# A change to a kernel

A Trainium2 kernel in raw Bass. Each change is traced through the code before it is run; then its result is given, and at the end why.

## The kernel

This version passes the check below. Parts that the changes do not touch are left out, as marked.

~~~python
from contextlib import ExitStack
import numpy as np
import concourse.bass as bass
from concourse import mybir
F32 = mybir.dt.float32
BF16 = mybir.dt.bfloat16
ALU = mybir.AluOpType
ACT = mybir.ActivationFunctionType
AX = mybir.AxisListType
P = 128
EPS = 1e-5
LOG = "natural_log"
LOG_EXP = "natural_log_exp_and_others"
def build(nc, a, out):
    B, S, DM = a["x"].shape
    TOK = B * S
    TILES = TOK // P
    DI = a["w_z"].shape[1]
    H2 = DI // P
    NG = DI // 64
    NSP = 8
    PAIRS = B // 2
    N = 2 * S
    CH = N // P
# ... lines 25 to 30 left out
    with ExitStack() as top:
        def sb(name, shape, dt=F32, ctx=top):
            return ctx.enter_context(nc.sbuf_tensor(name, shape, dt))
        def sem(name, ctx=top):
            return ctx.enter_context(nc.semaphore(name))
        X = sb("X", [P, TILES, DM])
# ... lines 37 to 39 left out
        lnv = sb("lnv", [P, TILES])
        rstd = sb("rstd", [P, TILES])
        eps = sb("eps", [P, 1])
        xhT = sb("xhT", [P, B, S + 2])
        O = xhT[:, :, 0:S].rearrange("p b (c d) -> p b c d", d=DM)
        x_back = [sem(f"x_back{i}") for i in range(2)]
        mamba(nc, a, X, xhT, O, ident, stats, mv, lnv, rstd, eps, x_v, bc_rows, x_back,
              dict(B=B, S=S, DM=DM, TILES=TILES, DI=DI, H2=H2, NG=NG, NSP=NSP, PAIRS=PAIRS, N=N,
                   CH=CH, STEPS=STEPS, ITEMS=ITEMS, SPI=SPI))
        experts(nc, a, X, O, xhT, ident, eps, out_v, x_back, dict(B=B, S=S, DM=DM, TILES=TILES))
def mamba(nc, a, X, xhT, O, ident, stats, mv, lnv, rstd, eps, x_v, bc_rows, x_back, k):
    B, S, DM, TILES, DI, H2, NG = (k[n] for n in ("B", "S", "DM", "TILES", "DI", "H2", "NG"))
    NSP, PAIRS, N, CH, STEPS, ITEMS, SPI = (
# ... lines 53 to 56 left out
    with ExitStack() as ctx:
        def sb(name, shape, dt=F32):
            return ctx.enter_context(nc.sbuf_tensor(name, shape, dt))
        def sem(name):
            return ctx.enter_context(nc.semaphore(name))
# ... lines 62 to 85 left out
        yp = ctx.enter_context(nc.psum_tensor("yp", [P, N], F32))
# ... lines 87 to 114 left out
        ln_ready = sem("ln_ready")
# ... lines 116 to 144 left out
        before = BEFORE.index
# ... lines 146 to 160 left out
        ON_POOL = (1, 4, 7, 10, 13)
# ... lines 162 to 183 left out
        def _(pe):
# ... lines 185 to 275 left out
            def body(n, par, uses, first, last):
                for s in range(STEPS):
                    if s == 3 and not last:
                        softplus(n + 1)
                    no = place(n, s)
                    if s == OUT:
                        if not first:
                            output(n - 1, 1 - par, no)
                    elif s in (CONV0, CONV1):
                        if not is_at(n, PAIRS - 2, PAIRS - 1):
                            project(s, n + 2, par, no)
                    elif not last:
                        project(s, n + 1, 1 - par, no)
                    if s:
                        sums(n, par, s - 1)
                    elif not first:
                        sums(n - 1, 1 - par, STEPS - 1)
# ... lines 293 to 296 left out
        def _(act):
# ... lines 298 to 302 left out
            def decays(n, par, uses, first, last, i):
# ... lines 304 to 318 left out
                for s in range(SPI):
                    col = (2 * h + g) * NSP + s0 + s
                    ins = nc.scalar.activation(factors[:, s, :].rearrange("p (b t) -> p b t", b=2)[:, :, 1:S], src[:, :, 1:S],
# ... lines 322 to 356 left out
            def inverse(part, t0, t1):
                act.wait_ge(mv_ready, t1)
                nc.scalar.activation(lnv[:, t0:t1], mv[:, t0:t1, 1], ACT.Ln, bias=eps[:, 0:1]).then_inc(ln_ready, 1)
                act.wait_ge(ln_ready, part + 1)
                nc.scalar.activation(rstd[:, t0:t1], lnv[:, t0:t1], ACT.Exp, scale=-0.5).then_inc(rstd_ready, 1)
# ... lines 362 to 398 left out
            def body(n, par, uses, first, last):
                nxt = uses + par if not isinstance(n, int) else (n + 1) // 2
                for s in range(STEPS):
                    for i in (2 * s, 2 * s + 1):
                        decays(n, par, uses, first, last, i)
                        if i == 6 and not last:
                            log(n + 1)
                    no = place(n, s - 1)
                    if s == 0:
                        if last:
                            act.wait_ge(mp_free, 8 * n + 6)
                            nc.scalar.activation(uz[:, par, 0:2, :], uz[:, par, 0:2, :], ACT.Silu).then_inc(silu_done, 1)
                        else:
                            evacuate(CONV1, n + 1, 1 - par, 8 if first else 8 * n + 7)
                            act.wait_ge(mp_free, 9 if first else 8 * n + 8)
                            nc.scalar.activation(uz[:, par, :, :], uz[:, par, :, :], ACT.Silu).then_inc(silu_done, 1)
                        nc.scalar.preload_act_table_set(LOG_EXP)
                    elif s == OUT + 1:
                        if not first:
                            evacuate(OUT, n - 1, 1 - par, no)
                        if not last:
                            softplus(n + 1)
                    elif s == CONV0 + 1:
                        if not is_at(n, PAIRS - 2, PAIRS - 1):
                            evacuate(CONV0, n + 2, par, no)
                    elif last:
                        pass
                    elif s == BC + 1:
                        parts(n + 1, 1 - par, nxt, no)
                    else:
                        if s == DELTA0 + 1:
                            act.wait_ge(dup_in[par][1], 64 * uses + 64)
                        evacuate(s - 1, n + 1, 1 - par, no)
                        if s == DELTA1 + 1:
                            negative_exp(n + 1, no)
# ... lines 434 to 437 left out
        def _(pool):
# ... lines 439 to 452 left out
            def body(n, par, uses, first, last):
                for i in range(ITEMS):
                    h, s0, g = item(i)
                    if i in (0, 8):
                        pool.wait_ge(dup_in[par][h], 64 * uses + 64)
                    if i == 0:
                        pool.wait_ge(b_in[par], 32 * uses + 32)
                    if i % 2 == 0 and not (first and i < RING):
                        pool.wait_ge(sum_done, STEPS * n + (i - RING) // 2 + 1)
                    nc.gpsimd.tensor_tensor(states[:, i % RING], b_dup[:, par, s0:s0 + SPI, :],
                                            dup[:, par, 1, h, g, :].unsqueeze(1).broadcast_to([P, SPI, N]),
                                            ALU.mult).then_inc(dbu_ready, 1)
                    if on_pool((i - LAG) % ITEMS):
                        if i >= LAG:
                            times_c(n, par, uses, i - LAG)
                        elif not first:
                            times_c(n - 1, 1 - par, 0, i - LAG + ITEMS)
# ... lines 470 to 474 left out
        def _(dve):
# ... lines 476 to 498 left out
            def norm(q):
                for n in range(QP * q, QP * q + QP):
                    if n >= 4:
                        dve.wait_ge(tp_ready, n - 3)
                    for c in range(CH):
                        t = CH * n + c
                        nc.vector.tensor_scalar(xh[:, n % 4, c, :], X[:, t, :], mv[:, t, 0:1], rstd[:, t:t + 1],
                                                ALU.subtract, ALU.mult).then_inc(xh_ready, 1)
# ... lines 507 to 532 left out
            def body(n, par, uses, first, last):
                for i in range(ITEMS):
                    ring, factors = states[:, i % RING], da[:, BUFFER[i]]
                    dve.wait_ge(da_ready, ITEMS * n + i + 1)
                    dve.wait_ge(dbu_ready, ITEMS * n + i + 1)
                    to = ring if on_pool(i) else factors
                    nc.vector.tensor_tensor_scan(to.rearrange("p s t -> p (s t)"), factors.rearrange("p s t -> p (s t)"),
                                                 ring.rearrange("p s t -> p (s t)"),
                                                 0.0, ALU.mult, ALU.add).then_inc(scan_done, 1)
                    if i == 0 and not first:
                        times_c(n - 1, 1 - par, ITEMS - 1)
                    if i in (1, 6):
                        dve.wait_ge(c_in[par][i // 6], 32 * uses + 32)
                    if i and not on_pool(i - 1):
                        times_c(n, par, i - 1)
                    if i == 3 and not first:
                        gate(n - 1, 1 - par, 1)
                    if i == 6 and not last:
                        lost(n + 1)
                    if i == 9 and not last:
                        inputs(n + 1, 1 - par)
                    if i == 11:
                        gate(n, par, 0)
# ... lines 556 to 560 left out
        def _(sp):
# ... lines 562 to 605 left out
            for i in range(2):
                half = slice(i * TILES // 2, (i + 1) * TILES // 2)
                sp.wait_ge(hc_dve, DVE_C * (PAIRS - 1 + i))
                sp.wait_ge(hc_pool, POOL_C * (PAIRS - 1 + i))
                sp.dma_start(X[:, half, :], x_v[:, half, :]).then_inc(x_back[i], 16)
def experts(nc, a, X, O, xhT, ident, eps, out_v, x_back, k):
    B, S, DM, TILES = (k[n] for n in ("B", "S", "DM", "TILES"))
    E, F = a["wgT"].shape[1:]
    CAP = int(S * 2.0 / E)
    FH = F // P
    PAIRS, N, CH = B // 2, 2 * S, 2 * S // P
    GB = P // E
    GROUPS = B // GB
    SLOTS = E * CAP
    EG = SLOTS // P
    Y = O
    with ExitStack() as ctx:
        def sb(name, shape, dt=F32, c=ctx):
            return c.enter_context(nc.sbuf_tensor(name, shape, dt))
        def ps(name, shape, c):
            return c.enter_context(nc.psum_tensor(name, shape, F32))
        def sems(c, *names):
            return [c.enter_context(nc.semaphore(n)) for n in names]
# ... lines 629 to 637 left out
        row_t = sb("row_t", [P, S])
# ... lines 639 to 645 left out
        with ExitStack() as c:
            G4 = 4
            GP, GT = PAIRS // G4, TILES // G4
            st = sb("st", [P, TILES, 6], c=c)
            mvo = sb("mvo", [P, TILES, 2], c=c)
            part = sb("part", [P, 2, TILES], c=c)
# ... lines 652 to 659 left out
            tp, lp, yp = ps("tp3", [P, N], c), ps("lp3", [P, N], c), ps("yp3", [P, N], c)
# ... lines 661 to 682 left out
            gp_ready, gl_ready, up_ready, hs_ready, yp_ready, yp_free = sems(
# ... lines 684 to 691 left out
            def _(sp):
                for tile, name in ((gate_wT, "gate_wT"), (wsgT, "wsgT"), (wsuT, "wsuT"), (wsdT, "wsdT")):
                    sp.dma_start(tile[:], a[name]).then_inc(wf_loaded, 16)
            @block.gpsimd
            def _(pool):
# ... lines 697 to 701 left out
                nc.gpsimd.affine_select(out=mask_b[:], in_=mask_b[:], compare_op=ALU.is_ge, fill=0.0, base=0,
                                        pattern=[[-E, GB]], channel_multiplier=1).then_inc(masks_ready, 1)
                pool.wait_ge(masks_ready, 1)
                nc.gpsimd.affine_select(out=mask_b[:], in_=mask_b[:], compare_op=ALU.is_ge, fill=0.0, base=E - 1,
                                        pattern=[[E, GB]], channel_multiplier=-1).then_inc(masks_ready, 1)
# ... lines 707 to 711 left out
                for half in range(2):
                    pool.wait_ge(x_back[half], 16)
                    with pool.Fori(half * PAIRS // 2, (half + 1) * PAIRS // 2) as n:
                        pool.wait_ge(on_ready, CH * n + CH)
                        gx = X[:, bass.ds(CH * n, CH), :].rearrange("p (b c) d -> p b c d", c=2)
                        nc.gpsimd.tensor_tensor(gx, gx, O[:, bass.ds(2 * n, 2)], ALU.add).then_inc(x_ready, 1)
                for g in range(GROUPS):
                    pool.wait_ge(found, GROUPS * (CAP // 8 - 1) + g + 1)
                    nc.gpsimd.tensor_tensor(w_x[:, g].rearrange("p (e c) -> p e c", e=E), me,
                                            best[:, g].unsqueeze(1).broadcast_to([P, E, CAP]), ALU.mult).then_inc(w_expanded, 1)
            @block.scalar
            def _(act):
                def inverse(g, mvt, r, l, ready, l_ready, r_ready):
                    nc.scalar.preload_act_table_set(LOG_EXP)
                    act.wait_ge(ready, 2 * g + 2)
                    nc.scalar.activation(lno[:, l, bass.ds(g * GT, GT)], mvt[:, bass.ds(g * GT, GT), 1], ACT.Ln,
                                         scale=1.0 / P, bias=eps[:, 0:1]).then_inc(l_ready, 1)
                    act.wait_ge(l_ready, g + 1)
                    nc.scalar.activation(r[:, bass.ds(g * GT, GT)], lno[:, l, bass.ds(g * GT, GT)], ACT.Exp,
                                         scale=-0.5).then_inc(r_ready, 1)
# ... lines 732 to 735 left out
                def turned(n, i):
# ... lines 737 to 739 left out
                    nc.scalar.activation(hT[:, i, :], tp[:], ACT.Copy).then_inc(hT_ready, 1)
# ... lines 741 to 746 left out
                def evacuate(n):
                    act.wait_ge(yp_ready, n + 1)
                    nc.scalar.activation(Y[:, bass.ds(2 * n, 2)], yp[:].rearrange("p (b c d) -> p b c d", b=2, d=DM),
                                         ACT.Copy).then_inc(yp_free, 1)
                def body(g):
                    for i in range(GP):
                        n = GP * g + i
                        gelus(n)
                        if i == 1:
                            inverse_o(g + 1)
                        if i < 3:
                            turned(n + 1, i + 1)
                            evacuate(n)
                        else:
                            inverse_x(g + 1)
                            evacuate(n)
                            turned(n + 1, 0)
# ... lines 764 to 771 left out
                nc.scalar.activation(L[:], L[:], ACT.Exp).then_inc(exp_done, 1)
# ... lines 773 to 778 left out
            def _(dve):
                def statistics(g, which, source, s_ready, mvt, m_ready):
                    for t in range(GT * g, GT * g + GT):
                        nc.vector.bn_stats(st[:, t, :], source(t)).then_inc(s_ready, 1)
                    dve.wait_ge(s_ready, GT * g + GT)
                    gs = bass.ds(g * GT, GT)
                    s_ap, d_ap = part[:, 0, gs], part[:, 1, gs]
                    nc.vector.tensor_tensor(s_ap, st[:, gs, 1], st[:, gs, 4], ALU.add).then_inc(comb_ready, 1)
                    nc.vector.tensor_tensor(d_ap, st[:, gs, 1], st[:, gs, 4], ALU.subtract).then_inc(comb_ready, 1)
                    nc.vector.tensor_tensor(mvt[:, gs, 1], st[:, gs, 2], st[:, gs, 5], ALU.add).then_inc(comb_ready, 1)
                    dve.wait_ge(comb_ready, 8 * g + 4 * which + 3)
                    nc.vector.tensor_scalar(mvt[:, gs, 0], s_ap, 0.5, None, ALU.mult).then_inc(m_ready, 1)
                    nc.vector.scalar_tensor_tensor(d_ap, d_ap, P / 4, d_ap, ALU.mult, ALU.mult).then_inc(comb_ready, 1)
                    dve.wait_ge(comb_ready, 8 * g + 4 * which + 4)
                    nc.vector.tensor_tensor(mvt[:, gs, 1], mvt[:, gs, 1], d_ap, ALU.add).then_inc(m_ready, 1)
# ... lines 794 to 804 left out
                def norm(n, par):
                    if not is_at(n, 0, 1):
                        dve.wait_ge(tp_ready, n - 1)
                    for i in range(CH):
                        ins = normed(dve, xf[:, par, i, :], CH * n + i)
                    ins.then_inc(xf_ready, 1)
# ... lines 811 to 814 left out
                def products(n):
                    if not is_at(n, 0):
                        dve.wait_ge(yp_ready, n)
                    for h in range(FH):
                        dve.wait_ge(up_ready, FH * n + h + 1)
                        dve.wait_ge(gl_ready, FH * n + h + 1)
                        nc.vector.tensor_tensor(hs[:, h], gl[:, h], up[:, h], ALU.mult).then_inc(hs_ready, 1)
                def body(g):
                    for i in range(GP):
                        n, par = GP * g + i, i % 2
                        take_logits(n)
                        products(n)
                        if i < 2:
                            norm(n + 2, par)
                        if i == 0:
                            statistics_o(g + 1)
                        elif i == 1:
                            norm_o(g + 1)
                        elif i == 2:
                            statistics_x(g + 1)
                        else:
                            dve.wait_ge(rx_ready, g + 2)
                            norm(n + 1, 1 - par)
                            norm(n + 2, par)
                statistics_o(0)
                dve.wait_ge(iota_ready, 2)
                nc.vector.tensor_copy(row_t[:], i_t[:]).then_inc(copied, 1)
                nc.vector.tensor_copy(col_t[:], i_p[:]).then_inc(copied, 1)
                norm_o(0)
                dve.wait_ge(masks_ready, 2 + GB)
                nc.vector.tensor_copy(pick_b[:], mask_b[:].unsqueeze(2).broadcast_to([P, GB, P])).then_inc(copied, 1)
# ... lines 846 to 858 left out
                nc.vector.tensor_reduce(top[:], L[:], AX.X, ALU.max).then_inc(soft, 1)
                dve.wait_ge(soft, 1)
                nc.vector.tensor_tensor(L[:], L[:], top[:].unsqueeze(2).broadcast_to(wide), ALU.subtract).then_inc(soft, 1)
                products(LAST[0])
                dve.wait_ge(exp_done, 1)
                nc.vector.tensor_reduce(den[:], L[:], AX.X, ALU.add).then_inc(soft, 1)
# ... lines 865 to 869 left out
                for h in range(2):
                    nc.vector.tensor_tensor(scores[:, h], lv[:, h], dv[:, h].unsqueeze(2).broadcast_to([P, B, E]),
                                            ALU.mult).then_inc(sc_ready, 1)
# ... lines 873 to 891 left out
                for g in range(GROUPS):
                    nc.vector.tensor_tensor(idx_x[:, g].rearrange("p (e c) -> p e c", e=E), me,
                                            best_f[:, g].unsqueeze(1).broadcast_to([P, E, CAP]), ALU.mult).then_inc(expanded, 1)
# ... lines 895 to 900 left out
            def _(pe):
                def turn(n, par):
# ... lines 903 to 905 left out
                    for i in range(CH):
                        mm = nc.tensor.transpose(tp[:, i * P:(i + 1) * P], xf[:, par, i, :], ident[:])
                    mm.then_inc(tp_ready, 1)
                def logits(n, k):
# ... lines 910 to 912 left out
                    for i in range(CH):
                        mm = nc.tensor.matmul(lp[:, i * E:(i + 1) * E], hT[:, k, i * P:(i + 1) * P], gate_wT[:],
                                              start=True, stop=True)
                    mm.then_inc(lp_ready, 1)
# ... lines 917 to 925 left out
                def down(n):
# ... lines 927 to 929 left out
                    for i in range(CH):
                        for h in range(FH):
                            mm = nc.tensor.matmul(yp[:, i * DM:(i + 1) * DM], hs[:, h, i * P:(i + 1) * P], wsdT[:, h, :],
                                                  start=(h == 0), stop=(h == FH - 1))
                    mm.then_inc(yp_ready, 1)
                def body(g):
                    for k in range(GP):
                        n, par = GP * g + k, k % 2
                        logits(n, k)
                        gate_up(n, k)
                        if k < 3:
                            turn(n + 1, 1 - par)
                        down(n)
                        if k == 3:
                            turn(n + 1, 1 - par)
# ... lines 945 to 955 left out
                for g in range(GROUPS):
                    for h in range(2):
                        mm = nc.tensor.transpose(sp_t[g][:, h * P:(h + 1) * P],
                                                 scores[:, h, g * GB:(g + 1) * GB, :].rearrange("p b e -> p (b e)"), ident[:])
                    mm.then_inc(turned_s, 1)
# ... lines 961 to 964 left out
                for g in range(GROUPS):
                    for w, (x, mask, ready) in enumerate(((idx_x, pick_b[:, :, 0], expanded), (w_x, mask_b[:], w_expanded))):
                        pe.wait_ge(ready, g + 1)
                        for e in range(EG):
                            mm = nc.tensor.matmul(sl[:, g, w, e, :], x[:, g, e * P:(e + 1) * P], mask, start=True, stop=True)
                mm.then_inc(sl_ready, 1)
        XG = sb("XG", [P, E, B, CAP])
# ... lines 972 to 974 left out
        def load_weights(sp, n, par):
            for tile, name in zip(weights, ("wgT", "wuT", "wdT")):
                sp.dma_start(tile[:, par], a[name][:, bass.ds(n, 1)]).then_inc(w_in[par], 16)
# ... lines 978 to 981 left out
        scatter(nc, X, Y, [first_out[:, 0]] + [XO[:, g] for g in range(EG - 1)], row_t, slot_i, slot_w, eps, out_v, k)
def by_two(eng, count, body, tail=1):
    body(0, 0)
    with eng.Fori(0, (count - tail) // 2) as j:
        body(2 * j + 1, 1)
        body(2 * j + 2, 0)
    for n in range(count - tail, count):
        body(n, n % 2)
def is_at(n, *values):
    return isinstance(n, int) and n in values
def gather(nc, XG, normed, idx_x, pick_b, col_t, load_weights, k):
    E, B, CAP = XG.shape[1:]
    SLOTS, GB, DM = E * CAP, pick_b.shape[1], k["DM"]
    with ExitStack() as c:
        def sb(name, shape, dt=F32):
            return c.enter_context(nc.sbuf_tensor(name, shape, dt))
        xt = sb("xt", [P, B, 2, DM])
        x_hi, x_lo = sb("x_hi", [P, B, 2, DM], BF16), sb("x_lo", [P, 2, 2, 2, DM], BF16)
        ib = sb("ib", [P, 2, SLOTS], BF16)
        hot = sb("hot", [P, 2, 2, SLOTS], BF16)
        ip = c.enter_context(nc.psum_tensor("ip", [P, 2, SLOTS], F32))
        xp = c.enter_context(nc.psum_tensor("xp", [P, 2, SLOTS], F32))
        ip_ready, ib_ready, hot_ready, xt_ready, hi_ready, rest_ready, mid_ready, low_ready, xp_ready, xp_free = [
            c.enter_context(nc.semaphore(n + "_g")) for n in (
                "ip_ready", "ib_ready", "hot_ready", "xt_ready", "hi_ready", "rest_ready", "mid_ready", "low_ready",
                "xp_ready", "xp_free")]
        block = c.enter_context(nc.Block())
        @block.sync
        def _(sp):
            load_weights(sp, 0, 0)
            load_weights(sp, 1, 1)
        @block.tensor
        def _(pe):
            def indices(n, par, g, b):
                if not is_at(n, 0, 1):
                    pe.wait_ge(ib_ready, n - 1)
                nc.tensor.matmul(ip[:, par], pick_b[:, bass.ds(b, 1), :], idx_x[:, g, :], start=True, stop=True
                                 ).then_inc(ip_ready, 1)
            def take(n, par):
                if not is_at(n, 0, 1):
# ... lines 1022 to 1024 left out
                for h in range(2):
                    parts = x_hi[:, bass.ds(n, 1), h, :], x_lo[:, par, 0, h, :], x_lo[:, par, 1, h, :]
                    for i, part in enumerate(parts):
                        mm = nc.tensor.matmul(xp[:, par], part, hot[:, par, h, :], start=(h + i == 0), stop=(h + i == 3))
                mm.then_inc(xp_ready, 1)
            indices(0, 0, 0, 0)
            indices(1, 1, 0, 1)
            for g in range(B // GB):
# ... lines 1033 to 1036 left out
                with pe.Fori(int(g == 0), GB // 2 - 1) as j:
                    for i in range(2):
                        indices(GB * g + 2 * j + i + 2, i, g, 2 * j + i + 2)
                        take(GB * g + 2 * j + i, i)
                for b in range(GB - 2, GB):
                    if g < B // GB - 1:
                        indices(GB * g + b + 2, b % 2, g + 1, b + 2 - GB)
                    take(GB * g + b, b % 2)
        @block.scalar
        def _(act):
            def index_copy(n, par):
                act.wait_ge(ip_ready, n + 1)
                if not is_at(n, 0, 1):
                    act.wait_ge(hot_ready, n - 1)
                nc.scalar.activation(ib[:, par], ip[:, par], ACT.Copy).then_inc(ib_ready, 1)
            def high(n):
                act.wait_ge(xt_ready, 2 * n + 2)
                nc.scalar.activation(x_hi[:, bass.ds(n, 1)], xt[:, bass.ds(n, 1)], ACT.Copy).then_inc(hi_ready, 1)
            def middle(n, par):
                act.wait_ge(rest_ready, n + 1)
                if not is_at(n, 0, 1):
                    act.wait_ge(xp_ready, n - 1)
                nc.scalar.activation(x_lo[:, par:par + 1, 0], xt[:, bass.ds(n, 1)], ACT.Copy).then_inc(mid_ready, 1)
            def body(n, par):
                if not is_at(n, B - 2, B - 1):
                    index_copy(n + 2, par)
                    middle(n + 2, par)
                if not is_at(n, B - 4, B - 3, B - 2, B - 1):
                    high(n + 4)
                act.wait_ge(xp_ready, n + 1)
                nc.scalar.activation(XG[:, :, bass.ds(n, 1), :], xp[:, par].rearrange("p (e c) -> p e c", e=E), ACT.Copy
                                     ).then_inc(xp_free, 1)
# ... lines 1069 to 1074 left out
            by_two(act, B, body, 5)
            act.wait_ge(xp_free, B)
        @block.vector
        def _(dve):
            def norms(n):
                for h in range(2):
                    normed(dve, xt[:, bass.ds(n, 1), h, :], 2 * n + h).then_inc(xt_ready, 1)
            def body(n, par):
                dve.wait_ge(ib_ready, n + 1)
                if not is_at(n, 0, 1):
                    dve.wait_ge(xp_ready, n - 1)
                for h in range(2):
                    mark = nc.vector.tensor_scalar(hot[:, par, h, :], ib[:, par], col_t[:, h:h + 1], None, ALU.is_equal)
                mark.then_inc(hot_ready, 1)
                if not is_at(n, B - 4, B - 3, B - 2, B - 1):
                    norms(n + 4)
            for n in range(4):
                norms(n)
            by_two(dve, B, body, 5)
        @block.gpsimd
        def _(pool):
            def rest(n):
                pool.wait_ge(hi_ready, n + 1)
                nc.gpsimd.tensor_tensor(xt[:, bass.ds(n, 1)], xt[:, bass.ds(n, 1)], x_hi[:, bass.ds(n, 1)], ALU.subtract).then_inc(rest_ready, 1)
            def low(n, par):
                pool.wait_ge(mid_ready, n + 1)
                nc.gpsimd.tensor_tensor(x_lo[:, par:par + 1, 1], xt[:, bass.ds(n, 1)], x_lo[:, par:par + 1, 0], ALU.subtract
                                        ).then_inc(low_ready, 1)
            def body(n, par):
                if not is_at(n, B - 2, B - 1):
                    low(n + 2, par)
                if not is_at(n, B - 4, B - 3, B - 2, B - 1):
                    rest(n + 4)
# ... lines 1108 to 1112 left out
            by_two(pool, B, body, 5)
            pool.wait_ge(low_ready, B)
def run_experts(nc, XG, XO, first_out, weights, w_in, load_weights):
    E, B, CAP = XG.shape[1:]
    wg, wu, wd = weights
    FH = wd.shape[2]
    CB = B // 2
    M = CB * CAP
    DM = wd.shape[3]
    BT = P // CAP
    EP = P // CAP
    with ExitStack() as c:
        def sb(name, shape):
            return c.enter_context(nc.sbuf_tensor(name, shape, F32))
        gl, hx = sb("glx", [P, FH, M]), sb("hx", [P, 2, FH, M])
        gp = c.enter_context(nc.psum_tensor("gpx", [P, FH, M], F32))
        up = c.enter_context(nc.psum_tensor("upx", [P, FH, M], F32))
        dp = c.enter_context(nc.psum_tensor("dpx", [P, 2, M], F32))
        gp_ready, up_ready, gl_ready, hx_ready, dp_ready, dp_free = [
            c.enter_context(nc.semaphore(n)) for n in ("gpx_ready", "upx_ready", "glx_ready", "hx_ready", "dpx_ready", "dpx_free")]
        block = c.enter_context(nc.Block())
        @block.sync
        def _(sp):
            with sp.Fori(0, E // 2 - 1) as j:
                for par in range(2):
                    n = 2 * j + 2 + par
                    sp.wait_ge(dp_ready, 2 * n - 2)
                    load_weights(sp, n, par)
        @block.tensor
        def _(pe):
            def up_gate(n, par, chunk):
                k = 2 * n + chunk
                for h in range(FH):
                    if not is_at(k, 0):
                        pe.wait_ge(hx_ready, FH * (k - 1) + h + 1)
                    x = XG[:, bass.ds(n, 1), CB * chunk:CB * chunk + CB]
                    nc.tensor.matmul(gp[:, h], wg[:, par, h * P:(h + 1) * P], x, start=True, stop=True).then_inc(gp_ready, 1)
                    nc.tensor.matmul(up[:, h], wu[:, par, h * P:(h + 1) * P], x, start=True, stop=True).then_inc(up_ready, 1)
            def down(n, par, chunk):
                k = 2 * n + chunk
                pe.wait_ge(hx_ready, FH * k + FH)
                if not is_at(k, 0, 1):
                    pe.wait_ge(dp_free, k - 1)
                for q in range(M // P):
                    for h in range(FH):
                        mm = nc.tensor.matmul(dp[:, chunk, q * DM:(q + 1) * DM], hx[:, chunk, h, q * P:(q + 1) * P],
                                              wd[:, par, h, :], start=(h == 0), stop=(h == FH - 1))
                mm.then_inc(dp_ready, 1)
# ... lines 1161 to 1170 left out
            with pe.Fori(0, E // 2 - 1) as j:
# ... lines 1172 to 1175 left out
        def _(act):
            def gelus(k):
                for h in range(FH):
                    act.wait_ge(gp_ready, FH * k + h + 1)
                    if not is_at(k, 0):
                        act.wait_ge(hx_ready, FH * (k - 1) + h + 1)
                    nc.scalar.activation(gl[:, h], gp[:, h], ACT.Gelu).then_inc(gl_ready, 1)
            def put_away(n, e, chunk, dst):
                act.wait_ge(dp_ready, 2 * n + chunk + 1)
                for b in range(BT):
                    to = dst[CAP * e:CAP * e + CAP, :, CB * chunk:CB * chunk + CB, :].rearrange(
                        "p g (q b) d -> p (g q) b d", b=BT)[:, :, b, :]
                    ins = nc.scalar.activation(to, dp[CAP * b:CAP * b + CAP, chunk].rearrange("p (q d) -> p q d", d=DM), ACT.Copy)
                ins.then_inc(dp_free, 1)
            def group(g, dst):
                for e in range(EP):
                    n = EP * g + e
                    gelus(2 * n + 1)
                    put_away(n, e, 0, dst)
                    if not is_at(n, E - 1):
                        gelus(2 * n + 2)
                    put_away(n, e, 1, dst)
            gelus(0)
            group(0, first_out)
            with act.Fori(1, E // EP - 1) as g:
                group(g, XO[:, bass.ds(g - 1, 1)])
            group(E // EP - 1, XO[:, E // EP - 2:E // EP - 1])
            act.wait_ge(dp_free, 2 * E)
        @block.vector
        def _(dve):
            def body(k, par):
                for h in range(FH):
                    dve.wait_ge(gl_ready, FH * k + h + 1)
                    dve.wait_ge(up_ready, FH * k + h + 1)
                    if not is_at(k, 0, 1):
                        dve.wait_ge(dp_ready, k - 1)
                    nc.vector.tensor_tensor(hx[:, par, h], gl[:, h], up[:, h], ALU.mult).then_inc(hx_ready, 1)
            by_two(dve, 2 * E, body)
            dve.wait_ge(hx_ready, FH * 2 * E)
def scatter(nc, X, Y, made, row_t, slot_i, slot_w, eps, out_v, k):
# ... lines 1216 to 1225 stand in the diff
            return c.enter_context(nc.sbuf_tensor(name, shape, F32))
        put = sb("put", [P, 2, EG, S])
        dist = sb("dist", [P, 2, AE, S])
        neg_i, neg_w = sb("neg_i", [P, AE, B]), sb("neg_w", [P, AE, B])
# ... lines 1230 to 1346 stand in the diff
    arrays = lay_out(inputs)
    nc = bacc.Bacc("TRN2", target_bir_lowering=False, num_devices=1)
    feeds, aps = {}, {}
    for name, v in arrays.items():
        feeds[f"in_{name}"] = v
        aps[name] = nc.dram_tensor(f"in_{name}", v.shape, mybir.dt.from_np(v.dtype), kind="ExternalInput").ap()
    shape = inputs["L0_attn_x"].shape
    out = nc.dram_tensor("out", shape, F32, kind="ExternalOutput").ap()
    build(nc, aps, out)
    r = run_bass_kernel_spmd(nc, [feeds], core_ids=[0])
    return r.results[0]["out"]
def lay_out(inputs):
    i = {n.removeprefix("L0_"): np.asarray(v) for n, v in inputs.items()}
    DI, E, F, D = i["attn_out_proj_w"].shape[0], *i["ffn_Wg"].shape
    def rows(w):
        return np.ascontiguousarray(w.reshape(-1, P, w.shape[1]).transpose(1, 0, 2))
    wx = i["attn_x_proj_w"]
    bc = np.concatenate([wx[:, DI + 16:DI + 32], wx[:, DI:DI + 16]], 1)
    return {
        "x": np.ascontiguousarray(i["attn_x"]),
        "w_u": np.ascontiguousarray(i["attn_in_proj_w"][:, 0:DI]),
        "w_z": np.ascontiguousarray(i["attn_in_proj_w"][:, DI:]),
        "conv_w": np.ascontiguousarray(i["attn_conv_w"][:, 0, :].T),
        "conv_b": np.ascontiguousarray(i["attn_conv_b"].reshape(-1, P).T),
        "w_xdT": rows(wx[:, 0:DI].T),
        "w_dt": rows(i["attn_dt_proj_w"]),
        "w_bc": rows(bc),
        "dt_b": np.ascontiguousarray(i["attn_dt_proj_b"].reshape(-1, P).T),
        "w_out": rows(i["attn_out_proj_w"]),
        "a_log": np.ascontiguousarray(i["attn_A_log"].reshape(DI // 64, 64, 2, 8).transpose(2, 1, 0, 3).reshape(P, -1)),
        "dskip": np.ascontiguousarray(i["attn_D_param"].reshape(-1, P).T),
        "gate_wT": np.ascontiguousarray(i["ffn_gate_w"].T),
        "wgT": np.ascontiguousarray(i["ffn_Wg"].transpose(2, 0, 1)),
# ... lines 1380 to 1385 left out
~~~

## The check

Each version is built for the chip and then run in the instruction-level simulator with its race detector on. The run must end, and the outputs must be finite and agree with the reference within bounds. A version can fail by a data race, a semaphore race, a deadlock, NaN or inf, wrong values, a read of memory that it has not written, or a refusal by the build. The simulator fills memory that was never written with NaN and refuses most reads of bytes that still belong to an earlier tile. The race detector takes semaphore waits and drains, with what follows from them, as order. Queue order serves between TensorE's matmuls and transposes, except in the row-tile case below; on another engine it does not order a compute instruction's write after an earlier compute instruction's read, whatever the distance. It also counts as data races, when nothing orders them, two engines on one PSUM bank and 32-partition quadrant, reads included; two matmuls from different row tiles of one tiling mode into one bank and quadrant; and two Pool instructions in which different Q7 cores both read or both write the same 16 partitions, the cores being counted from each operand's start partition. A wait on an engine's compute instruction covers its earlier compute instructions. Most reads of SBUF or PSUM bytes last written under another tensor's name are refused, padding included.

## Change 1, to the kernel above

~~~diff
--- before.py
+++ after.py
@@ -1216,10 +1216,9 @@
     S, DM, TILES = k["S"], k["DM"], k["TILES"]
     B, EG = k["B"], len(made)
     G4, GB = 4, B // 4
-    PB = GB // 2
-    AT = GB
-    DE = EG // 2
-    AE = EG - DE
+    GT, CHUNKS = 2 * GB, GB // 2
+    AE = 2
+    ON_DVE, ON_POOL, ON_ACT = 0, 1, 2
     slot_ib, slot_wb = (v[:].rearrange("p e g b -> p e (g b)") for v in (slot_i, slot_w))
     with ExitStack() as c:
         def sb(name, shape):
@@ -1230,117 +1229,179 @@
         st, part = sb("st5", [P, TILES, 6]), sb("part5", [P, 3, TILES])
         mean, lnv, rstd, shift = [sb(n, [P, TILES]) for n in ("mean5", "lnv5", "rstd5", "shift5")]
         yp = c.enter_context(nc.psum_tensor("yss", [P, 2, 512], F32))
-        (neg_ready, dist_ready, put_act, put_dve, yp_ready, y_ready, st_ready, sq_ready, var_ready, ln_ready, r_ready,
-         shift_ready, n_dve, n_act, x_dve, x_pool, stored) = [c.enter_context(nc.semaphore(f"{n}5")) for n in (
-             "neg_ready", "dist_ready", "put_act", "put_dve", "yp_ready", "y_ready", "st_ready", "sq_ready", "var_ready",
-             "ln_ready", "r_ready", "shift_ready", "n_dve", "n_act", "x_dve", "x_pool", "stored")]
+        (neg_ready, dist_ready, put_act, put_dve, put_pool, yp_ready, y_ready, st_ready, sq_ready, var_ready, ln_ready,
+         r_ready, shift_ready, n_dve, n_act, x_dve, x_pool, stored) = [c.enter_context(nc.semaphore(f"{n}5")) for n in (
+             "neg_ready", "dist_ready", "put_act", "put_dve", "put_pool", "yp_ready", "y_ready", "st_ready", "sq_ready",
+             "var_ready", "ln_ready", "r_ready", "shift_ready", "n_dve", "n_act", "x_dve", "x_pool", "stored")]
         block = c.enter_context(nc.Block())
+        def group(g):
+            return slice(GT * g, GT * (g + 1))
+        def dve_tiles(g):
+            return 3 if g < G4 - 1 else 2
+        def tiles_of(g, chunk):
+            first = GT * g + 4 * chunk
+            return range(first, first + dve_tiles(g)), range(first + dve_tiles(g), first + 4)
+        def dve_count(g, chunk):
+            return 3 * CHUNKS * g + dve_tiles(g) * (chunk + 1)
+        def act_count(g, chunk):
+            return CHUNKS * g + (4 - dve_tiles(g)) * (chunk + 1)
+        def chunk_of(v, g, chunk):
+            first = GB * g + 2 * chunk
+            return v[:, first:first + 2]
+        Xb = X[:].rearrange("p (b c) d -> p b c d", c=2)
         @block.tensor
         def _(pe):
-            def body(n, par):
+            for n in range(B):
                 pe.wait_ge(put_dve, n + 1)
+                pe.wait_ge(put_pool, n + 1)
                 pe.wait_ge(put_act, n + 1)
-                if not is_at(n, 0, 1):
+                if n > 1:
                     pe.wait_ge(y_ready, n - 1)
                 for h in range(2):
                     for g in range(EG):
-                        mm = nc.tensor.matmul(yp[:, par, h * DM:(h + 1) * DM], put[:, par, g, h * P:(h + 1) * P],
-                                              made[g][:, bass.ds(n, 1), :], start=(g == 0), stop=(g == EG - 1))
+                        mm = nc.tensor.matmul(yp[:, n % 2, h * DM:(h + 1) * DM], put[:, n % 2, g, h * P:(h + 1) * P],
+                                              made[g][:, n, :], start=(g == 0), stop=(g == EG - 1))
                 mm.then_inc(yp_ready, 1)
-            by_two(pe, B, body, 3)
         @block.scalar
         def _(act):
-            def places(n, par):
+            def places(n):
                 for e in range(AE):
-                    nc.scalar.activation(dist[:, par, e], row_t[:], ACT.Abs, bias=neg_i[:, e, bass.ds(n, 1)]
-                                         ).then_inc(dist_ready, 1)
-                if not is_at(n, 0, 1):
+                    nc.scalar.activation(dist[:, n % 2, e], row_t[:], ACT.Abs, bias=neg_i[:, e, n:n + 1]).then_inc(dist_ready, 1)
+                if n > 1:
                     act.wait_ge(yp_ready, n - 1)
                 for e in range(AE):
                     act.wait_ge(dist_ready, AE * n + e + 1)
-                    ins = nc.scalar.activation(put[:, par, DE + e], dist[:, par, e], ACT.Relu,
-                                               scale=neg_w[:, e, bass.ds(n, 1)], bias=slot_wb[:, DE + e, bass.ds(n, 1)])
+                    ins = nc.scalar.activation(put[:, n % 2, ON_ACT + e], dist[:, n % 2, e], ACT.Relu,
+                                               scale=neg_w[:, e, n:n + 1], bias=slot_wb[:, ON_ACT + e, n:n + 1])
                 ins.then_inc(put_act, 1)
-            nc.scalar.preload_act_table_set(LOG)
-            nc.scalar.activation(neg_i[:], slot_ib[:, DE:], ACT.Copy, scale=-1.0).then_inc(neg_ready, 1)
-            nc.scalar.activation(neg_w[:], slot_wb[:, DE:], ACT.Copy, scale=-1.0).then_inc(neg_ready, 1)
+            def inverse(g):
+                act.wait_ge(var_ready, g + 1)
+                nc.scalar.activation(lnv[:, group(g)], part[:, 2, group(g)], ACT.Ln, scale=1.0 / P, bias=eps[:, 0:1]
+                                     ).then_inc(ln_ready, 1)
+                act.wait_ge(ln_ready, g + 1)
+                nc.scalar.activation(rstd[:, group(g)], lnv[:, group(g)], ACT.Exp, scale=-0.5).then_inc(r_ready, 1)
+            def norm(g, chunk):
+                act.wait_ge(shift_ready, g + 1)
+                for t in tiles_of(g, chunk)[1]:
+                    yt = Y[:, t // 2, t % 2, :]
+                    nc.scalar.activation(yt, yt, ACT.Identity, scale=rstd[:, t:t + 1], bias=shift[:, t:t + 1]).then_inc(n_act, 1)
+            nc.scalar.preload_act_table_set(LOG_EXP)
+            nc.scalar.activation(neg_i[:], slot_ib[:, ON_ACT:], ACT.Copy, scale=-1.0).then_inc(neg_ready, 1)
+            nc.scalar.activation(neg_w[:], slot_wb[:, ON_ACT:], ACT.Copy, scale=-1.0).then_inc(neg_ready, 1)
             act.wait_ge(neg_ready, 2)
-            by_two(act, B, places, 3)
-            act.wait_ge(var_ready, 1)
-            nc.scalar.activation(lnv[:], part[:, 2, :], ACT.Ln, scale=1.0 / P, bias=eps[:, 0:1]).then_inc(ln_ready, 1)
-            act.wait_ge(ln_ready, 1)
-            nc.scalar.activation(rstd[:], lnv[:], ACT.Exp, scale=-0.5).then_inc(r_ready, 1)
-            act.wait_ge(shift_ready, 1)
-            for g in range(G4):
-                for t in range(2 * GB * (g + 1) - AT, 2 * GB * (g + 1)):
-                    yt = Y[:, t // 2, t % 2, :]
-                    ins = nc.scalar.activation(yt, yt, ACT.Identity, scale=rstd[:, t:t + 1], bias=shift[:, t:t + 1])
-                ins.then_inc(n_act, 1)
-            act.wait_ge(n_act, G4)
+            for n in range(B):
+                places(n)
+                g, i = (n - 11) // GB, (n - 11) % GB
+                if g >= 0:
+                    if i == 0:
+                        inverse(g)
+                    elif 1 <= i < 1 + CHUNKS:
+                        norm(g, i - 1)
+            inverse(G4 - 1)
+            for chunk in range(CHUNKS):
+                norm(G4 - 1, chunk)
+            act.wait_ge(n_act, act_count(G4 - 1, CHUNKS - 1))
         @block.vector
         def _(dve):
-            def places(n, par):
-                if not is_at(n, 0, 1):
+            def places(n):
+                if n > 1:
                     dve.wait_ge(yp_ready, n - 1)
-                for e in range(DE):
-                    ins = nc.vector.tensor_scalar(put[:, par, e, :], row_t[:], slot_ib[:, e, bass.ds(n, 1)],
-                                                  slot_wb[:, e, bass.ds(n, 1)], ALU.is_equal, ALU.mult)
-                ins.then_inc(put_dve, 1)
-            def body(n, par):
+                nc.vector.tensor_scalar(put[:, n % 2, ON_DVE, :], row_t[:], slot_ib[:, ON_DVE, n:n + 1],
+                                        slot_wb[:, ON_DVE, n:n + 1], ALU.is_equal, ALU.mult).then_inc(put_dve, 1)
+            def finish(n):
                 dve.wait_ge(yp_ready, n + 1)
-                yb = Y[:, bass.ds(n, 1)]
-                nc.vector.tensor_tensor(yb, yp[:, par, 0:2 * DM].rearrange("p (c d) -> p c d", c=2), yb, ALU.add
-                                        ).then_inc(y_ready, 1)
-                if not is_at(n, B - 1, B - 2):
-                    places(n + 2, par)
+                nc.vector.tensor_tensor(Y[:, n:n + 1], yp[:, n % 2, 0:2 * DM].rearrange("p (c d) -> p c d", c=2), Y[:, n:n + 1],
+                                        ALU.add).then_inc(y_ready, 1)
+                if n + 2 < B:
+                    places(n + 2)
                 dve.wait_ge(y_ready, n + 1)
                 for h in range(2):
-                    nc.vector.bn_stats(st[:, bass.ds(2 * n + h, 1), :], Y[:, bass.ds(n, 1), h, :]).then_inc(st_ready, 1)
-            places(0, 0)
-            places(1, 1)
-            by_two(dve, B, body, 3)
-            dve.wait_ge(st_ready, TILES)
-            total, diff, var = part[:, 0, :], part[:, 1, :], part[:, 2, :]
-            nc.vector.tensor_tensor(diff, st[:, :, 1], st[:, :, 4], ALU.subtract).then_inc(sq_ready, 1)
-            nc.vector.tensor_tensor(var, st[:, :, 2], st[:, :, 5], ALU.add).then_inc(sq_ready, 1)
-            nc.vector.tensor_tensor(total, st[:, :, 1], st[:, :, 4], ALU.add).then_inc(sq_ready, 1)
-            dve.wait_ge(sq_ready, 3)
-            nc.vector.scalar_tensor_tensor(diff, diff, P / 4, diff, ALU.mult, ALU.mult).then_inc(sq_ready, 1)
-            dve.wait_ge(sq_ready, 4)
-            nc.vector.tensor_tensor(var, var, diff, ALU.add).then_inc(var_ready, 1)
-            nc.vector.tensor_scalar(mean[:], total, 0.5, None, ALU.mult).then_inc(sq_ready, 1)
-            dve.wait_ge(sq_ready, 5)
-            dve.wait_ge(r_ready, 1)
-            nc.vector.scalar_tensor_tensor(shift[:], mean[:], -1.0, rstd[:], ALU.mult, ALU.mult).then_inc(shift_ready, 1)
-            def norm(g):
-                for t in range(2 * GB * g, 2 * GB * (g + 1) - AT):
-                    yt = Y[:, t // 2, t % 2, :]
-                    nc.vector.tensor_scalar(yt, yt, mean[:, t:t + 1], rstd[:, t:t + 1], ALU.subtract, ALU.mult
-                                            ).then_inc(n_dve, 1)
-            def add(g):
-                dve.wait_ge(n_dve, (2 * GB - AT) * (g + 1))
-                dve.wait_ge(n_act, g + 1)
-                xv = X[:, 2 * (GB * g + PB):2 * GB * (g + 1), :].rearrange("p (b c) d -> p b c d", c=2)
-                nc.vector.tensor_tensor(xv, xv, Y[:, GB * g + PB:GB * (g + 1)], ALU.add).then_inc(x_dve, 1)
-            norm(0)
-            for g in range(1, G4):
-                norm(g)
-                add(g - 1)
-            add(G4 - 1)
+                    nc.vector.bn_stats(st[:, 2 * n + h, :], Y[:, n, h, :]).then_inc(st_ready, 1)
+            def variance(g):
+                gs = group(g)
+                total, diff, var = (part[:, i, gs] for i in range(3))
+                dve.wait_ge(st_ready, GT * (g + 1))
+                nc.vector.tensor_tensor(diff, st[:, gs, 1], st[:, gs, 4], ALU.subtract).then_inc(sq_ready, 1)
+                nc.vector.tensor_tensor(var, st[:, gs, 2], st[:, gs, 5], ALU.add).then_inc(sq_ready, 1)
+                nc.vector.tensor_tensor(total, st[:, gs, 1], st[:, gs, 4], ALU.add).then_inc(sq_ready, 1)
+                dve.wait_ge(sq_ready, 5 * g + 3)
+                nc.vector.scalar_tensor_tensor(diff, diff, P / 4, diff, ALU.mult, ALU.mult).then_inc(sq_ready, 1)
+                dve.wait_ge(sq_ready, 5 * g + 4)
+                nc.vector.tensor_tensor(var, var, diff, ALU.add).then_inc(var_ready, 1)
+                nc.vector.tensor_scalar(mean[:, gs], total, 0.5, None, ALU.mult).then_inc(sq_ready, 1)
+            def offset(g):
+                gs = group(g)
+                dve.wait_ge(sq_ready, 5 * g + 5)
+                dve.wait_ge(r_ready, g + 1)
+                nc.vector.scalar_tensor_tensor(shift[:, gs], mean[:, gs], -1.0, rstd[:, gs], ALU.mult, ALU.mult
+                                               ).then_inc(shift_ready, 1)
+            def norm(t):
+                yt = Y[:, t // 2, t % 2, :]
+                nc.vector.tensor_scalar(yt, yt, mean[:, t:t + 1], rstd[:, t:t + 1], ALU.subtract, ALU.mult).then_inc(n_dve, 1)
+            def add(chunk):
+                g = G4 - 1
+                dve.wait_ge(n_dve, dve_count(g, chunk))
+                dve.wait_ge(n_act, act_count(g, chunk))
+                xv = chunk_of(Xb, g, chunk)
+                nc.vector.tensor_tensor(xv, xv, chunk_of(Y, g, chunk), ALU.add).then_inc(x_dve, 1)
+            mine = [t for g in range(G4) for chunk in range(CHUNKS) for t in tiles_of(g, chunk)[0]]
+            places(0)
+            places(1)
+            for n in range(B):
+                finish(n)
+                g, i = (n - GB) // GB, n % GB
+                if g >= 0:
+                    if i == 0:
+                        variance(g)
+                    elif i >= 2:
+                        if i == 2:
+                            offset(g)
+                        for t in mine[3 * CHUNKS * g + 2 * (i - 2):3 * CHUNKS * g + 2 * (i - 1)]:
+                            norm(t)
+            variance(G4 - 1)
+            offset(G4 - 1)
+            for chunk in range(CHUNKS):
+                for t in tiles_of(G4 - 1, chunk)[0]:
+                    norm(t)
+                if chunk == 2:
+                    add(1)
+            add(3)
         @block.gpsimd
         def _(pool):
-            with pool.Fori(0, G4) as g:
-                pool.wait_ge(n_dve, (2 * GB - AT) * g + 2 * PB)
-                xv = X[:, bass.ds(2 * GB * g, 2 * PB), :].rearrange("p (b c) d -> p b c d", c=2)
-                nc.gpsimd.tensor_tensor(xv, xv, Y[:, bass.ds(GB * g, PB)], ALU.add).then_inc(x_pool, 1)
+            def places(n):
+                if n > 1:
+                    pool.wait_ge(yp_ready, n - 1)
+                nc.gpsimd.tensor_scalar(put[:, n % 2, ON_POOL, :], row_t[:], slot_ib[:, ON_POOL, n:n + 1],
+                                        slot_wb[:, ON_POOL, n:n + 1], ALU.is_equal, ALU.mult).then_inc(put_pool, 1)
+            def add(g, chunk):
+                pool.wait_ge(n_dve, dve_count(g, chunk))
+                pool.wait_ge(n_act, act_count(g, chunk))
+                xv = chunk_of(Xb, g, chunk)
+                nc.gpsimd.tensor_tensor(xv, xv, chunk_of(Y, g, chunk), ALU.add).then_inc(x_pool, 1)
+            for n in range(B):
+                places(n)
+                g, i = (n - 15) // GB, (n - 15) % GB
+                if g >= 0 and i < CHUNKS:
+                    add(g, i)
+            for i in range(B - 15 - GB * (G4 - 2), CHUNKS):
+                add(G4 - 2, i)
+            add(G4 - 1, 0)
+            add(G4 - 1, 2)
         @block.sync
         def _(sp):
-            with sp.Fori(0, G4) as g:
-                sp.wait_ge(x_dve, g + 1)
-                sp.wait_ge(x_pool, g + 1)
-                tiles = bass.ds(2 * GB * g, 2 * GB)
+            def store(tiles):
                 sp.dma_start(out_v[:, tiles, :], X[:, tiles, :]).then_inc(stored, 16)
-            sp.wait_ge(stored, 16 * G4)
+            for g in range(G4 - 1):
+                sp.wait_ge(x_pool, CHUNKS * (g + 1))
+                store(group(g))
+            for chunk in range(CHUNKS):
+                if chunk % 2 == 0:
+                    sp.wait_ge(x_pool, CHUNKS * (G4 - 1) + chunk // 2 + 1)
+                else:
+                    sp.wait_ge(x_dve, chunk // 2 + 1)
+                first = GT * (G4 - 1) + 4 * chunk
+                store(slice(first, first + 4))
+            sp.wait_ge(stored, 16 * (G4 - 1 + CHUNKS))
 def kernel(**inputs):
     import concourse.bacc as bacc
     from concourse.bass_utils import run_bass_kernel_spmd
~~~

### Trace

1. Hunks in order.
 - Constants: `PB`, `AT`, `DE` go; `GT, CHUNKS = 2 * GB, GB // 2`, `AE = 2`, and `ON_DVE, ON_POOL, ON_ACT = 0, 1, 2` come in. `dist`, `neg_i`, `neg_w` are sized by `AE`.
 - Semaphores: `put_pool` added (17 to 18). Helpers `group`, `dve_tiles`, `tiles_of`, `dve_count`, `act_count`, `chunk_of`, and the view `Xb`.
 - PE: loop unrolled, with an extra wait on `put_pool`; banks `yp[:, n % 2]`.
 - ACT: `inverse` and `norm` interleaved per group with `places`; the table set becomes `LOG_EXP`.
 - DVE: one slot row of `put` instead of two; `variance`/`offset`/`norm` per group; two final adds.
 - Pool: `places` for slot row 1, and `add` for fourteen chunks.
 - SP: three group stores and four chunk stores.

2. Sizes. The experts' `body` uses `i` 0..3 with `GP = PAIRS // G4`, so GP = 4, PAIRS = 16, B = 32. `gx` pairs CH tiles with two batches of two, so CH = 4, S = 256, TILES = 64. SLOTS = E*CAP = 512 and EG = 4. Hence GB = 8, GT = 16, CHUNKS = 4. Old AE was 4 - 2 = 2, so the buffers keep their size. Rows 0 (DVE), 1 (Pool) and 2, 3 (ACT) cover all four rows of `put`; no removed name is left in the printed function.

3. Is `put` ordered? Each writer has `if n > 1: wait_ge(yp_ready, n - 1)` before its write to half n % 2. For n = 2 that is yp_ready 1, so matmul 0 has finished reading half 0; for n = 31 it is 30, so batch 29. PE waits n + 1 on `put_dve`, `put_pool` and `put_act`; ACT increments only on its last Relu, and a completion wait covers the earlier one. Read and write are both ordered.

4. `dist` is rewritten by Abs of n before that trip's yp_ready wait. Could it overtake Relu of n - 2, which read the same half? In trip n - 1 ACT waits `dist_ready, AE * n + e + 1`, on Abs instructions issued after Relu n - 2. That wait covers Relu n - 2, and the suspicion falls.

5. `yp`: [P, 2, 512] fp32 is one bank per half. PE waits y_ready n - 1 before bank n % 2, so DVE's read in `finish(n - 2)` is over. DVE reads after yp_ready n + 1. No other engine touches these banks. Each accumulation (h, four g) starts with `start=(g == 0)` and finishes before the next h starts; clearing the bank's bits for h = 1 leaves h = 0 data intact, as the Trainium skill says of PSUM's `has_written` bits. `made[g][:, n, :]` is [P, DM], matching the output slice.

6. DVE statistics. `variance(g)` runs after `finish(8g + 8)`, and waits `st_ready, 16(g + 1)`: for g = 0 count 16, with 18 issued; for g = 3, after the loop, 64 of 64. sq_ready per group: diff, var, total make 5g + 3; the square makes 5g + 4; the mean makes 5g + 5. All come from DVE in that order, and the waits 5g + 3, 5g + 4, 5g + 5 match. Columns `gs` are disjoint between groups, so later bn_stats do not touch what is being read.

7. ACT schedule: inverse at n = 11, 19, 27, norms at 12..15, 20..23, 28..31; inverse(3) and its norms after the loop. DVE: variance at n = 8, 16, 24, offset at 10, 18, 26; tiles `mine[12g + 2(i - 2) : 12g + 2(i - 1)]` for i = 2..7, twelve per group, exactly three in each of four chunks. Group 3 takes two per chunk afterwards.

8. Deadlock? DVE at n = 10 sits in `offset(0)` on r_ready 1. By then it has issued `finish(10)` and `places(12)`. ACT must reach inverse(0) past `places(11)`, which needs yp_ready 10; DVE already saw 11. inverse(0) needs var_ready 1, given after `finish(8)`. ACT's norm(0,0) follows `places(12)`, needing yp_ready 11, also met. For g = 2: DVE at n = 26, ACT needs yp_ready 26 in places(27), while DVE's finish(26) saw 27. Closed for each group.

9. Pool: add(0,0) after places(15) waits n_dve 3 (reached at DVE n = 11) and n_act 1 (ACT n = 12). DVE's n = 11 needs put_pool 12 only. add(0,3) after places(18) waits 12 (DVE n = 15) and 4 (ACT n = 15). At n = 31 Pool does add(2,0); then `range(32 - 15 - 16, 4)` = 1, 2, 3 finishes group 2. Then add(3,0) and add(3,2). x_pool totals 14; no cycle appears.

10. Count functions. For g = 3, dve_count is 36 + 2(chunk + 1), ending at 44; act_count is 12 + 2(chunk + 1), ending at 20. ACT emits 12 for groups 0..2 and 8 for group 3: 20. DVE emits 36 + 8 = 44. Both in-order engines produce tiles in chunk order, so a count proves the right tiles.

11. Norm writes Y in place. Could DVE or ACT overwrite a tile while bn_stats still reads it? DVE waited st_ready 16(g + 1) inside variance(g); ACT waits shift_ready g + 1, which follows that wait. rstd reaches DVE through r_ready, and mean through sq_ready 5g + 5. DVE's own add waits n_dve for its own output. The four tiles of a chunk are disjoint bytes split between DVE and ACT.

12. X and stores. Pool owns all chunks of groups 0..2 and chunks 0, 2 of group 3; DVE owns 1 and 3. SP waits x_pool 4, 8, 12, then 13, x_dve 1, 14, x_dve 2. `first = 48 + 4 * chunk` matches batches 24 + 2 * chunk. Seven stores make 112, the final wait. X and Y chunk views are both [P, 2, 2, DM].

13. Legality. Pool's `tensor_scalar` reads and writes SBUF only, with two pointer scalars used as DVE used them, so no PSUM rule is touched. Pool operands keep the same partitions, so core k stays on its own. The Trainium skill puts exp and ln together in `natural_log_exp_and_others`, with cheap functions as filler in every set. The skill does not say whether Pool's `is_equal` with pointers has any limit; nothing printed refuses it.

14. First reads: `put` rows are written by all three engines before PE; `neg_i`, `neg_w` before `act.wait_ge(neg_ready, 2)`; each column of `part`, `mean`, `shift` and `rstd` before its use. Nothing is read unwritten.

15. Weighing: no fault was found. The riskiest access is the in-place normalisation of Y beside running statistics of later batches, closed by `dve.wait_ge(st_ready, GT * (g + 1))` and ACT's `shift_ready` wait. The remaining risk is the new Pool instruction form. The forecast is that it passes.

Verdict before the run: it passes the check (chance of passing: 88 in 100).

### Result

The version passed the check. It also gave the right result on a Trainium2 chip.

## Why change 1 passed

A near version deadlocked:

~~~text
DeadlockException: Deadlock detected!
simulate(): machine quiescent with 6 timeline(s) still parked — deadlock:
  The program has branches, so an instruction said to be still to come may never run.
  Core 0: ACT is stuck at I-7352 (UnconditionalBranch, just after kernel.py:1287): n_act5 (Sem225) is 19 and must be >= 20. Everything found on this core that adds to it has run; ACT I-6904 (Activation, kernel.py:1287) is the last in program order.
  Core 0: DVE is stuck at I-7227 (TensorTensor, kernel.py:1346): n_act5 (Sem225) is 19 and must be >= 20. Everything found on this core that adds to it has run; ACT I-6904 (Activation, kernel.py:1287) is the last in program order.
[cut]
~~~

From that version to this one:

~~~diff
--- before.py
+++ after.py
@@ -1296,6 +1296,6 @@
                     if i == 0:
                         inverse(g)
-                    elif 2 <= i < 2 + CHUNKS:
-                        norm(g, i - 2)
+                    elif 1 <= i < 1 + CHUNKS:
+                        norm(g, i - 1)
             inverse(G4 - 1)
             for chunk in range(CHUNKS):
~~~

A tight place is ACT's interleaving of normalisation with `places`. With B = 32 and GB = 8, `g, i = (n - 11) // GB, (n - 11) % GB` ends at n = 31 with g = 2, i = 4. Only group 3 is finished after the loop, so every chunk of group 2 must be handled by i = 4. `elif 1 <= i < 1 + CHUNKS:` uses i = 1 to 4, at n = 28 to 31, and just fits.

The near version used `elif 2 <= i < 2 + CHUNKS:`, that is i = 2 to 5. Group 2 would need n = 32 for its last chunk, so `norm(2, 3)` never ran. Groups 0 to 2 hold one ACT tile per chunk, so exactly one `n_act` increment is lost: 11 + 8 = 19. The message shows that value: `n_act5` is 19 and must be 20. ACT's closing `act.wait_ge(n_act, act_count(G4 - 1, CHUNKS - 1))` and a DVE TensorTensor, likely that of `add(3)`, both wait for 20.

The deciding rule comes from the code: the emitted increments must equal `act_count`, here 12 + 8 = 20. Pool avoids the same cut-off through `range(B - 15 - GB * (G4 - 2), CHUNKS)`, which completes group 2 after its loop.

The trace in hindsight. The forecast was right. Steps 7 and 10 decided it: step 7 places ACT's norms at "12..15, 20..23, 28..31", and step 10 counts 12 + 8 = 20 increments, the value that the near version misses by one. Step 9 likewise recounts Pool's remainder, 1, 2, 3. 

Step 15 ranked the in-place writes to Y as riskiest, while the near run shows that the narrow margin was the last ACT trip; the trace did not remark that n = 31 leaves no spare trip.

Step 2's sizes were inferred from printed lines, because the input shapes are not printed; 5 × CHUNKS = 20 in the message agrees with CHUNKS = 4. Step 13 left the Pool `is_equal` form with pointer scalars open; the build, simulator and chip run settle it for this case.

To carry over. When group work is interleaved at an offset into an unrolled loop, compute the group and item indices on the last trip and check that each item left over is run after the loop. Then compare the total increments with the final wait.
